# A change to a kernel

A Trainium2 kernel in raw Bass. Each change is traced through the code before it is run; then its result is given, and at the end why.

## The inputs

From the reference program:

~~~python
kernel_name = 'mk_vit_tower_cls_d2_tok_img1024_r4_7c70e9'
~~~

The reference program's inputs, by name, type and shape:

~~~text
x: float32 [32, 3, 96, 96]
cls_tok: float32 [1, 1, 256]
L0_tok_W: float32 [256, 768]
L0_tok_b: float32 [256]
L0_tok_cls_token: float32 [1, 1, 256]
L0_tok_pos_embed: float32 [1, 37, 256]
L0_attn_Wq: float32 [256, 256]
L0_attn_Wk: float32 [256, 256]
L0_attn_Wv: float32 [256, 256]
L0_attn_Wo: float32 [256, 256]
L0_ffn_w_gate: float32 [8, 256]
L0_ffn_w_in: float32 [8, 1024, 256]
L0_ffn_w_out: float32 [8, 256, 1024]
L1_attn_Wq: float32 [256, 256]
L1_attn_bq: float32 [256]
L1_attn_Wk: float32 [256, 256]
L1_attn_bk: float32 [256]
L1_attn_Wv: float32 [128, 256]
L1_attn_bv: float32 [128]
L1_attn_Wqv: float32 [512, 256]
L1_attn_bqv: float32 [512]
L1_attn_Ws: float32 [1, 48]
L1_attn_bs: float32 [1]
L1_attn_Wf: float32 [256, 256]
L1_attn_bf: float32 [256]
L1_attn_Wr1: float32 [512, 256]
L1_attn_br1: float32 [512]
L1_attn_Wr2: float32 [256, 512]
L1_attn_br2: float32 [256]
L1_attn_g1: float32 [256]
L1_attn_b1: float32 [256]
L1_attn_g2: float32 [256]
L1_attn_b2: float32 [256]
L1_ffn_W_fc: float32 [1024, 256]
L1_ffn_ln_w: float32 [1024]
L1_ffn_ln_b: float32 [1024]
L1_ffn_W_proj: float32 [256, 1024]
~~~

## The kernel

This version passes the check below. Parts that the changes do not touch are left out, as marked.

~~~python
from contextlib import ExitStack
import numpy as np
import concourse.bass as bass
from concourse import mybir
F32 = mybir.dt.float32
F32R = mybir.dt.float32r
BF16 = mybir.dt.bfloat16
ALU = mybir.AluOpType
ACT = mybir.ActivationFunctionType
AX = mybir.AxisListType.X
B, IMG, PATCH, CIN = 32, 96, 16, 3
D, H, HD, E, HID = 256, 16, 16, 8, 1024
S = (IMG // PATCH) ** 2 + 2
G = 3
R = G * S
T = -(-B // G)
LAST_SKIP = (G * T - B) * S
P = 128
NP = CIN * PATCH * PATCH // P
DC = D // P
HC = HID // P
RK = 8
QK = 32
HF = H // 2
HQ = H // 4
VW = RK * HD
VE = VW + RK + 1
# ... lines 28 to 30 left out
SCALE = HD ** -0.5
CI, CH, CB, CT, CC, CS, CK, CM = np.cumsum([0, P, HF, G, E * E, HD, HD, 4]).tolist()
CE = CM + HF * S
CW = CE + 2
G1, B1, G2, B2, BQ, BK, BR1, LNB, BQV, WSQ = np.cumsum([0, 2, 2, 2, 2, 2, 2, 4, HC, 4]).tolist()
VC = WSQ + 1
TOK, POS, BV, BF, BR2, WSO, BS = np.cumsum([0, D, D, VW, D, D, HD]).tolist()
RW = BS + 1
# ... lines 39 to 45 stand in the diff
PV_GROUPS = [(0, 3), (3, 3), (6, 3), (9, 3), (12, 2), (14, 2)]
# ... lines 47 to 65 left out
def ends(x):
    return x.rearrange("p a (q d) -> p a q d", d=HD)[:, :, 0:4:3, :]
def place(h):
    f, i, j = h // HF, h % HF // HQ, h % HQ
    return i * HF + f * HQ + j
def zero(t):
    return isinstance(t, int) and t == 0
def since(eng, sem, value):
    if not isinstance(value, int) or value > 0:
        eng.wait_ge(sem, value)
def vit_tower(nc, x_tiles, consts, vectors, rows, w_a, w_c, wqv, w_in, w_out, fc, proj, lnw, out):
    with ExitStack() as ctx:
        def sb(name, shape, dt=F32):
            return ctx.enter_context(nc.sbuf_tensor(name, shape, dt))
        def sems(names):
            return [ctx.enter_context(nc.semaphore(n)) for n in names.split()]
        cst = sb("cst", [P, CW])
# ... lines 83 to 85 left out
        raw = sb("raw", [P, C_END])
        wa = sb("wa", [P, 2, A_END], F32R)
        wc = sb("wc", [P, 2, SPLIT], F32R)
# ... lines 89 to 95 left out
        p_exp = sb("p_exp", [P, H, R])
        pt = sb("pt", [P, H, R])
        k_exp = sb("k_exp", [P, 2, HQ, R])
        q_exp = sb("q_exp", [P, 2, G, R + S])
        sc = sb("sc", [P, H, S])
        o1 = sb("o1", [P, H, VE])
        v1 = sb("v1", [P, VE])
        xth = [sb(f"xth{i}", [P, DC, R], F32R) for i in range(3)]
        xtl = [sb(f"xtl{i}", [P, DC, R], F32R) for i in range(3)]
        xn = sb("xn", [P, D])
        att = sb("att", [P, D])
# ... lines 107 to 110 left out
        y2 = sb("y2", [P, DC, R])
# ... lines 112 to 118 stand in the diff
        wq = sb("wq", [P, 4 * D])
        ones = sb("ones", [P, P])
# ... lines 121 to 127 stand in the diff
        cb = sb("cb", [P, H])
        vtab = sb("vtab", [P, VW + RK])
        mx = sb("mx", [P, 3, H * RK])
        mr = sb("mr", [P, 3, H])
# ... lines 132 to 137 left out
        qk_rows = raw[:, T * D:(T + 2) * D]
# ... lines 139 to 159 left out
        bk = [ctx.enter_context(nc.psum_tensor(f"bank{i}", [P, 512], F32)) for i in range(3)]
        score = ctx.enter_context(nc.psum_tensor("score", [P, 2, 512], F32))
        tb = [ctx.enter_context(nc.psum_tensor(f"tb{i}", [P, 512], F32)) for i in range(2)]
        bz = ctx.enter_context(nc.psum_tensor("bz", [P, 512], F32))
        bk2 = lambda i: score[:, i, :]
        wp_in = sems("wp0_in wp1_in wp2_in")
        wqkv_in = sems("wqkv0_in wqkv1_in")
        cst_in, vec_in, row_in, rest_in, wo_in, wc_in, wqv_in, x_in, expert_in, fc_in, proj_in, lnw_in, stored = sems(
            "cst_in vec_in row_in rest_in wo_in wc_in wqv_in x_in expert_in fc_in proj_in lnw_in stored")
        init, table, wa_hi, wa_lo, wc_split, x_split, prep, prep_mm = sems(
            "init table wa_hi wa_lo wc_split x_split prep prep_mm")
        patch_mm, embedded, qk_mm, qkv_mm, roped_parts, roped, v0_ready, qkT_mm = sems(
# ... lines 172 to 178 stand in the diff
        qk1_mm, v1_mm, qk1_out, qkT1_mm, v1_ready, pv1_mm, pv1_out, mix_step, mix_exp, x1_kept = sems(
            "qk1_mm v1_mm qk1_out qkT1_mm v1_ready pv1_mm pv1_out mix_step mix_exp x1_kept")
        wf_mm, r2_ready, h_r2, wr1_mm, wr1_out, r1T_mm, relu_32, wr2_mm, res1 = sems(
            "wf_mm r2_ready h_r2 wr1_mm wr1_out r1T_mm relu_32 wr2_mm res1")
        tern, tern_mm, fc_mm, gelu, g_stat, g_rstd, gT_mm, gT_hi, gT_lo, bw_ready, lnw_split, pw_ready, centred = sems(
            "tern tern_mm fc_mm gelu g_stat g_rstd gT_mm gT_hi gT_lo bw_ready lnw_split pw_ready centred")
        proj_mm, hb_ready, done = sems("proj_mm hb_ready done")
# ... lines 186 to 188 left out
        def turn_place(name):
            mm, hi, lo = sems(f"{name}_mm {name}_hi {name}_lo")
# ... lines 191 to 193 left out
        tA, t1, t2, t3, t4, tD = (turn_place(n) for n in ("xT", "c1T", "c2T", "attT", "c3T", "dT"))
        oT_hi, oT_lo = sems("oT_hi oT_lo")
# ... lines 196 to 199 left out
        def _(sp):
# ... lines 201 to 240 left out
            sp.dma_start(out[B * S - (R - LAST_SKIP):B * S, :], h[LAST_SKIP:R, T - 1, :]).then_inc(stored, 16)
            sp.wait_ge(stored, 16 * T)
        @block.gpsimd
        def _(gp):
            gp.memset(half[:], -0.5).then_inc(init, 1)
# ... lines 246 to 254 stand in the diff
                since(gp, patch_mm, t)
# ... lines 256 to 258 left out
                gp.tensor_tensor(xs[:, 1, :], x_raw[:], xs[:, 0, :].bitcast(F32), ALU.subtract).then_inc(x_split, 1)
# ... lines 260 to 404 left out
        def _(act):
# ... lines 406 to 413 left out
            def two(x):
                return x.rearrange("p (c r) -> p c r", c=DC)
# ... lines 416 to 441 left out
            def softmax_exp(n, batches=range(G)):
                act.wait_ge(shifted, 2 * n + 2)
                since(act, pt_mm, 4 * n)
                for b in batches:
                    act.activation(p_exp[0:R, :, b * S:(b + 1) * S], sc[0:R], ACT.Exp,
                                   bias=cst[0:R, CB + b:CB + b + 1], scale=SCALE).then_inc(exps, 1)
            def pt_out(n, free, groups):
                for g in groups:
                    act.wait_ge(pt_mm, 4 * n + g + 1)
                    if g == 0:
# ... lines 452 to 482 stand in the diff
            a1_v(1)
            a1_q(1)
            expert_hi(1)
            with act.Fori(2, E) as t:
# ... lines 487 to 494 left out
            def c1_gate(t):
                act.wait_ge(gate_step, GS * t + 2)
                act.activation(gl[0:R, 3, :], gl[0:R, 0, :], ACT.Exp, bias=gl[0:R, 1, 0:1]).then_inc(gate_exp, 1)
            def c2_x(t, chunks):
                if zero(t):
                    act.wait_ge(oT_lo, T)
# ... lines 501 to 510 stand in the diff
                act.activation(r_rows[0:R], bz[0:R, :], ACT.Copy).then_inc(wr1_out, 1)
            def c2_q(t, halves):
                act.wait_ge(qkT1_mm, 2 * t + 1)
                for f in halves:
                    act.activation(qd(f), tb[0][:, f * R:(f + 1) * R].rearrange("p (b s) -> p b s", b=G),
                                   ACT.Identity, bias=vec[:, BQ + f:BQ + f + 1]).then_inc(q_ready, 1)
# ... lines 517 to 521 left out
            def c2_pv(t, groups):
                if zero(t):
                    act.wait_ge(qkT_mm, 2 * T)
                for g in groups:
                    h0, k = PV_GROUPS[g]
                    act.wait_ge(pv1_mm, 6 * t + g + 1)
                    if g == 0:
                        since(act, mix_step, MS * t)
                    act.activation(o1[0:R, h0:h0 + k, :],
                                   score[0:R, g % 2, 0:k * VE].rearrange("p (h d) -> p h d", h=k), ACT.Copy).then_inc(pv1_out, 1)
# ... lines 532 to 548 left out
            def c1_scale(t, experts):
                if zero(t):
                    act.wait_ge(pv0_mm, T)
                for e in experts:
# ... lines 553 to 555 left out
                    act.activation(scaled[0:R, e % 4, :], bk[1 + e // 2 % 2][0:R, (e % 2) * D:(e % 2 + 1) * D], ACT.Copy,
                                   scale=gl[0:R, 7, e:e + 1]).then_inc(moe_scaled, 1)
            def c_step(i):
# ... lines 559 to 562 left out
                c1_scale(i - 1, (0, 1))
# ... lines 564 to 570 stand in the diff
                c2_pv(i - 3, (5,))
# ... lines 572 to 612 left out
            def d2_hi(t, halves=(0, 1)):
                if zero(t):
                    act.wait_ge(moe_mm, 4 * T)
                for q in halves:
# ... lines 617 to 619 left out
                    act.activation(gth[:, 4 * q:4 * q + 4, :], score[:, q, 0:4 * R].rearrange("p (c r) -> p c r", c=4),
                                   ACT.Copy).then_inc(gT_hi, 1)
            def d_step(i, first, last):
# ... lines 623 to 626 left out
                    d1_gelu(i - 2)
# ... lines 628 to 651 stand in the diff
            tern_sum(1)
# ... lines 653 to 657 left out
            c1_gate(1)
# ... lines 659 to 665 stand in the diff
            c1_x(2)
            c1_scale(1, (7,))
            softmax_exp(0 + T, (0, 1, 2))
# ... lines 669 to 674 left out
            c1_scale(2, (0, 1))
# ... lines 676 to 682 stand in the diff
            c2_pv(0, (5,))
# ... lines 684 to 695 left out
            c1_scale(3, (0, 1))
# ... lines 697 to 703 stand in the diff
            c2_pv(1, (5,))
# ... lines 705 to 723 left out
            c1_scale(10, (0, 1))
# ... lines 725 to 731 stand in the diff
            c2_pv(8, (5,))
# ... lines 733 to 749 left out
# ... lines 750 to 756 stand in the diff
# ... lines 757 to 797 left out
        def _(dve):
# ... lines 799 to 809 left out
            def normed(n, src, dst, t, free):
                dve.wait_ge(n["rstd"], t + 1)
                since(dve, *free)
                V.tensor_scalar(dst, src, n["at"][0:R, 6:7], n["at"][0:R, 9:10], ALU.subtract, ALU.mult).then_inc(n["normed"], 1)
            def two(x):
                return x.rearrange("p (c r) -> p c r", c=DC)
            def turn_lo(tp, xh, xl, src, t):
                dve.wait_ge(tp["hi"], t + 1)
                V.tensor_tensor(xl[:], src, xh[:].bitcast(F32), ALU.subtract).then_inc(tp["lo"], 1)
# ... lines 819 to 825 stand in the diff
                V.tensor_tensor(wa[:, 1, a:b], raw[:, a:b], wa[:, 0, a:b].bitcast(F32), ALU.subtract).then_inc(wa_lo, 1)
            dve.wait_ge(x_split, 1)
            V.tensor_tensor(xs[:, 1, :], x_raw[:], xs[:, 0, :].bitcast(F32), ALU.subtract).then_inc(x_split, 1)
# ... lines 829 to 831 left out
            V.tensor_tensor(row[0:R, TOK:TOK + D], row[0:R, TOK:TOK + D], row[0:R, POS:POS + D], ALU.add).then_inc(table, 1)
# ... lines 833 to 868 left out
            def softmax_sub(n, halves=(0, 1)):
                dve.wait_ge(s_max, n + 1)
                since(dve, exps, 3 * n)
                for f in halves:
                    V.tensor_tensor(sc[0:R, f * HF:(f + 1) * HF, :], s[:, f],
                                    smax[0:R, f * HF:(f + 1) * HF].unsqueeze(2).broadcast_to([R, HF, S]),
                                    ALU.subtract).then_inc(shifted, 1)
            def a1_pt(n, groups):
                for g in groups:
                    dve.wait_ge(pt_mm, 4 * n + g + 1)
                    if g == 1:
# ... lines 880 to 895 stand in the diff
            def expert_lo(e):
                dve.wait_ge(we_hi, e + 1)
                V.tensor_tensor(we_l[:, :, e, :], bz[:].rearrange("p (m n) -> p m n", m=DC),
                                we_h[:, :, e, :].bitcast(F32), ALU.subtract).then_inc(we_lo, 1)
# ... lines 900 to 910 left out
# ... lines 911 to 917 stand in the diff
# ... lines 918 to 920 left out
                for c in range(DC):
                    V.tensor_tensor(tmp[:, c * VW:(c + 1) * VW].rearrange("p (r d) -> p r d", r=RK),
                                    wv[:, c, 0:VW].rearrange("p (r d) -> p r d", r=RK), wso.broadcast_to([P, RK, HD]),
                                    ALU.mult).then_inc(table, 1)
# ... lines 925 to 932 left out
                V.tensor_copy(vtab[:, 0:VW], row[:, BV:BV + VW]).then_inc(prep, 1)
                bl = tmp[:, 3 * VW:3 * VW + 4]
                V.tensor_scalar(bl, cst[:, CK:CK + 4], vec[:, WSQ:WSQ + 1], float(QK) ** -0.5, ALU.mult, ALU.mult).then_inc(table, 1)
                dve.wait_ge(table, 7)
                for c in range(4):
                    V.tensor_scalar(tmp[:, 3 * VW + 4 + 4 * c:3 * VW + 8 + 4 * c], bl, vec[:, BQV + c:BQV + c + 1], None,
# ... lines 939 to 955 stand in the diff
# ... lines 956 to 960 left out
# ... lines 961 to 973 stand in the diff
# ... lines 974 to 1020 left out
            def gate(t, k):
# ... lines 1022 to 1025 left out
                if k == 0:
                    dve.wait_ge(gate_mm, t + 1)
                else:
                    dve.wait_ge(gate_step, GS * t + k)
# ... lines 1030 to 1036 stand in the diff
                    ins = V.tensor_tensor(g8[0:R, 0], other, mine, ALU.subtract)
                elif k == 3:
                    ins = V.scalar_tensor_tensor(g8[0:R, 1], g8[0:R, 0], 0.0, before, ALU.is_equal, ALU.mult)
                elif k == 4:
                    ins = V.scalar_tensor_tensor(g8[0:R, 1], g8[0:R, 0], 0.0, g8[0:R, 1], ALU.is_gt, ALU.add)
                elif k == 5:
                    ins = V.tensor_reduce(g[:, 4, :], g8[0:R, 1], AX, ALU.add)
                elif k == 6:
                    dve.wait_ge(gate_exp, t + 1)
                    ins = V.scalar_tensor_tensor(g[:, 5, :], g[:, 4, :], 1.5, g[:, 3, :], ALU.is_lt, ALU.mult, accum_out=g[:, 6, 0:1])
                elif k == 7:
                    ins = V.reciprocal(g[:, 6, 1:2], g[:, 6, 0:1])
                else:
                    ins = V.tensor_scalar(g[:, 7, :], g[:, 5, :], g[:, 6, 1:2], None, ALU.mult)
# ... lines 1051 to 1053 left out
            def c2_k(t, halves):
                dve.wait_ge(qkT1_mm, 2 * t + 2)
                for f in halves:
                    kT = tb[1][:, f * R:(1 + f) * R].unsqueeze(1).broadcast_to([P, HQ, R])
# ... lines 1058 to 1069 stand in the diff
                c = mx[0:R, 0].rearrange("p (h r) -> p h r", h=H)
                ex = mx[0:R, 1].rearrange("p (h r) -> p h r", h=H)
                w = mx[0:R, 2].rearrange("p (h r) -> p h r", h=H)
                o = o1[0:R, :, 0:VW].rearrange("p h (r d) -> p h r d", r=RK)
# ... lines 1074 to 1078 left out
                if k == 0:
                    ins = V.reciprocal(rden, o1[0:R, :, VE - 1])
                elif k == 1:
                    ins = V.tensor_tensor(c, o1[0:R, :, VW:VW + RK], over(rden), ALU.mult)
                elif k == 2:
                    dve.wait_ge(v1_ready, 2 * t + 2)
                    ins = V.tensor_tensor(c, c, over(qvs[0:R, t, :]), ALU.add)
                elif k == 3:
                    ins = V.tensor_reduce(top, c, AX, ALU.max)
                elif k == 4:
                    ins = V.tensor_tensor(c, c, over(top), ALU.subtract)
# ... lines 1090 to 1100 left out
                elif k < 12:
                    n = RK >> (k - 9)
                    ins = V.tensor_tensor(o[:, :, 0:n], o[:, :, 0:n], o[:, :, n:2 * n], ALU.add)
                else:
                    since(dve, t3["mm"], t)
                    ins = V.tensor_tensor(att[0:R].rearrange("p (h d) -> p h d", h=H), o[:, :, 0], o[:, :, 1], ALU.add)
# ... lines 1107 to 1113 left out
            def c_step(i):
# ... lines 1115 to 1123 left out
                c3_sum(i - 4)
# ... lines 1125 to 1130 stand in the diff
                mix(i - 3, 0)
# ... lines 1132 to 1139 left out
                mix(i - 3, 5)
# ... lines 1141 to 1147 stand in the diff
                mix(i - 3, 7)
# ... lines 1149 to 1242 left out
                    d2_out(i - 3)
# ... lines 1244 to 1253 stand in the diff
            a1_embed(9)
# ... lines 1255 to 1258 left out
            a1_normed(9)
# ... lines 1260 to 1269 stand in the diff
            a1_embed(10)
# ... lines 1271 to 1274 left out
            a1_normed(10)
# ... lines 1276 to 1294 stand in the diff
            aggr(n1, 0)
# ... lines 1296 to 1330 left out
            gate(1, 6)
# ... lines 1332 to 1337 stand in the diff
            softmax_max(0 + T)
# ... lines 1339 to 1345 stand in the diff
            gate(2, 2)
# ... lines 1347 to 1356 left out
            gate(2, 6)
# ... lines 1358 to 1363 stand in the diff
            mix(0, 1)
# ... lines 1365 to 1370 left out
            mix(0, 5)
# ... lines 1372 to 1378 stand in the diff
            mix(0, 7)
# ... lines 1380 to 1397 left out
            c3_sum(0)
# ... lines 1399 to 1404 stand in the diff
            mix(1, 0)
# ... lines 1406 to 1413 left out
            mix(1, 5)
# ... lines 1415 to 1421 stand in the diff
            mix(1, 7)
# ... lines 1423 to 1441 left out
            c3_sum(7)
# ... lines 1443 to 1448 stand in the diff
            mix(8, 1)
# ... lines 1450 to 1453 left out
            softmax_max(9 + T)
# ... lines 1455 to 1461 stand in the diff
            mix(8, 7)
# ... lines 1463 to 1471 left out
            c3_sum(8)
# ... lines 1473 to 1478 stand in the diff
            mix(9, 1)
# ... lines 1480 to 1483 left out
            softmax_max(10 + T)
# ... lines 1485 to 1491 stand in the diff
            mix(9, 10)
# ... lines 1493 to 1557 left out
        def _(pe):
# ... lines 1559 to 1562 left out
            def product(dst, xh, xl, w, at, width, cols):
                a, b = cols
                for c in range(DC):
                    o = at + c * width
                    last = mm3(dst, xh[:, c, :], xl[:, c, :], w[:, 0, o + a:o + b], w[:, 1, o + a:o + b], c == 0, c == DC - 1)
                return last
# ... lines 1569 to 1594 left out
            def a1_qT(t):
                pe.wait_ge(roped, t + 1)
                since(pe, pt_odd, 2 * t)
                turned(tb[1][:, 0:2 * R], rq[:, 0:D]).then_inc(qkT_mm, 1)
            def a1_kT(t):
                pe.wait_ge(roped, t + 1)
# ... lines 1601 to 1607 stand in the diff
                    for i in range(2):
                        pe.matmul(score[0:R, i, 0:HF * S], idb[0:R, 0:R], cmask[0:R], start=True, stop=False)
                for f in range(2):
                    for b in range(G):
# ... lines 1612 to 1619 left out
            def turn_p(n, before=None, groups=range(4)):
# ... lines 1621 to 1623 left out
                for g in groups:
# ... lines 1625 to 1630 left out
                    last.then_inc(pt_mm, 1)
            def a2_pv(t):
                pe.wait_ge(pt_even, 2 * t + 2)
                pe.wait_ge(pt_odd, 2 * t + 2)
                pe.wait_ge(v0_ready, t + 1)
                for c in range(DC):
# ... lines 1637 to 1648 stand in the diff
                product(tb[0][0:R, 0:D], xth[1], xtl[1], wa, A_O, D, (0, D)).then_inc(wo_mm, 1)
            def combine(e, m, chunks=range(HC)):
                if m == 0 and 0 in chunks:
                    pe.wait_ge(expert_in, 32 * e + 32)
                    since(pe, we_lo, e)
                for c in chunks:
                    last = pe.matmul(bz[:, m * D:(m + 1) * D], ebuf[:, 0, c * D + m * P:c * D + (m + 1) * P],
# ... lines 1656 to 1662 stand in the diff
            pe.wait_ge(wa_lo, 5)
            a1_qk(0)
            a1_v(0)
            combine(0, 0, (0, 1, 2, 3))
# ... lines 1667 to 1673 left out
            def prep_qv():
# ... lines 1675 to 1681 left out
                pe.matmul(bz[:, 2 * H:3 * H], ones[:], pre[:, 3 * VW + 4:3 * VW + 20], start=True, stop=True).then_inc(prep_mm, 1)
            def a1_turn(t, groups=range(4)):
                turn_p(t, (res0, t), groups)
            def a_step(t):
                scores(t - 1, True)
                a1_x(t)
# ... lines 1688 to 1695 stand in the diff
                a1_patch(t + 1)
# ... lines 1697 to 1713 left out
            def c1_x(t):
                if zero(t):
                    pe.wait_ge(tA["lo"], T)
                elif isinstance(t, int):
                    pe.wait_ge(gate_step, GS * (t - 1) + 1)
                turn(t1, bk[0][:, 0:2 * R], xn, n1["normed"], t)
            def c1_gate(t):
# ... lines 1721 to 1727 stand in the diff
                    pe.wait_ge(k_ready, 2 * T)
                    pe.wait_ge(v0_ready, T)
                for p in pairs:
                    since(pe, moe_scaled, E * t + 2 * (p - 1))
                    for c in range(DC):
                        last = mm3(bk[1 + p % 2][0:R, :], xth[0][:, c, :], xtl[0][:, c, :],
                                   we_h[:, c, 2 * p:2 * p + 2, :].rearrange("p e d -> p (e d)"),
                                   we_l[:, c, 2 * p:2 * p + 2, :].rearrange("p e d -> p (e d)"), c == 0, c == DC - 1)
                    last.then_inc(moe_mm, 1)
            def c2_x(t):
                if zero(t):
# ... lines 1739 to 1762 stand in the diff
                pe.wait_ge(v1_ready, 2 * t + 2)
                turn_p(t + T, None, groups)
            def c2_pv(t, groups):
                pe.wait_ge(pt_even, 2 * (t + T) + 2)
                pe.wait_ge(pt_odd, 2 * (t + T) + 2)
                pe.wait_ge(v1_ready, 2 * t + 2)
                for g in groups:
                    h0, k = PV_GROUPS[g]
                    if g >= 2:
                        pe.wait_ge(pv1_out, 6 * t + g - 1)
                    for i in range(k):
                        last = pe.matmul(score[0:R, g % 2, i * VE:(i + 1) * VE], pt[0:R, place(h0 + i), :], v1[0:R, :],
                                         start=True, stop=True)
                    last.then_inc(pv1_mm, 1)
# ... lines 1777 to 1799 left out
            def c_step(i):
# ... lines 1801 to 1804 left out
# ... lines 1805 to 1821 stand in the diff
# ... lines 1822 to 1927 left out
# ... lines 1928 to 1933 stand in the diff
            c1_x(2)
# ... lines 1935 to 1941 stand in the diff
            c2_turn_p(0, (2, 3))
            c2_x(1)
# ... lines 1944 to 1958 stand in the diff
# ... lines 1959 to 1962 left out
            c2_pv(1, (2, 3))
# ... lines 1964 to 1980 stand in the diff
            c1_moe(4, (1,))
# ... lines 1982 to 1989 left out
# ... lines 1990 to 2004 stand in the diff
# ... lines 2005 to 2008 left out
# ... lines 2009 to 2021 stand in the diff
# ... lines 2022 to 2049 left out
def lay_out(i):
# ... lines 2051 to 2053 left out
    def chunks(w, c):
        return w.reshape(c, P, -1).transpose(1, 0, 2).reshape(P, -1)
# ... lines 2056 to 2068 left out
    ws = a["L1_attn_Ws"].reshape(-1)
    for at, v in ((BV, a["L1_attn_bv"]), (BF, a["L1_attn_bf"]), (BR2, a["L1_attn_br2"]), (WSO, ws[QK:]), (BS, a["L1_attn_bs"])):
        rows[:, at:at + v.size] = v
    vectors = np.concatenate(
        [column(a["L1_attn_g1"], 2), column(a["L1_attn_b1"], 2), column(a["L1_attn_g2"], 2), column(a["L1_attn_b2"], 2),
         column(a["L1_attn_bq"], 2), column(a["L1_attn_bk"], 2), column(a["L1_attn_br1"], 4), column(a["L1_ffn_ln_b"], HC),
         column(a["L1_attn_bqv"], 4), np.tile(ws[:QK], 4)[:, None]], 1)
# ... lines 2076 to 2084 stand in the diff
        "w_a": w_a, "w_c": w_c, "wqv": chunks(a["L1_attn_Wqv"], 4),
        "w_in": a["L0_ffn_w_in"].reshape(E, P, HC * D), "w_out": a["L0_ffn_w_out"].transpose(0, 2, 1).reshape(E, P, HC * D),
        "fc": chunks(a["L1_ffn_W_fc"].T, DC), "proj": chunks(a["L1_ffn_W_proj"].T, HC),
        "lnw": np.broadcast_to(a["L1_ffn_ln_w"], (R, HID)),
# ... lines 2089 to 2099 left out
~~~

## The check

Each version is built for the chip and then run in the instruction-level simulator with its race detector on. The run must end, and the outputs must be finite and agree with the reference within bounds. A version can fail by a data race, a semaphore race, a deadlock, NaN or inf, wrong values, a read of memory that it has not written, or a refusal by the build. The simulator fills memory that was never written with NaN and refuses most reads of bytes that still belong to an earlier tile.

## Change 1, to the kernel above

~~~diff
--- before.py
+++ after.py
@@ -39,7 +39,9 @@
 A_P, A_QKV, A_O, A_END = np.cumsum([0, NP * D, DC * 3 * D, DC * D]).tolist()
 W_PARTS = [(A_P + i * 2 * D, A_P + (i + 1) * 2 * D) for i in range(3)] + [(A_QKV + i * 3 * D, A_QKV + (i + 1) * 3 * D) for i in range(2)] + [(A_O, A_END)]
 W2 = VW + RK + H
-C_QK, C_V, C_G, C_F, C_R1, C_R2, C_END = np.cumsum([0, DC * 2 * D, DC * W2, DC * E, DC * D, DC * 2 * D, 4 * D]).tolist()
+WQ = D + VW + RK
+W4 = 2 * D + W2
+C_QK, C_G, C_F, C_R1, C_R2, C_END = np.cumsum([0, DC * W4, DC * E, DC * D, DC * 2 * D, 4 * D]).tolist()
 SPLIT = C_F + C_R2 - C_R1
 C_R1S = C_F
 CHUNK = SPLIT // E
@@ -112,7 +114,6 @@
         attT = sb("attT", [P, DC, R])
         scaled = sb("scaled", [P, 4, D])
         v0 = scaled[:, 0:2, :].rearrange("p a (b x) -> p (a b) x", x=4 * HD)
-        hsum = scaled[:, 2, 0:4 * HD]
         idb = sb("idb", [P, P], BF16)
         cmask = sb("cmask", [P, HF * S], BF16)
         half = sb("half", [P, 1])
@@ -121,7 +122,8 @@
         ones_r = sb("ones_r", [P, R], F32R)
         small = sb("small", [P, 6 * 20])
         smax = sb("smax", [P, H])
-        rinv0 = att[:, 0:2 * R]
+        psum_rows = sb("psum_rows", [P, 2, H])
+        inside = sb("inside", [P, G])
         gl = sb("gl", [P, 8, E])
         g8 = sb("g8", [P, 2, E, E])
         qvs = sb("qvs", [P, T, H])
@@ -172,7 +174,8 @@
             "patch_mm embedded qk_mm qkv_mm roped_parts roped v0_ready qkT_mm")
         q_ready, k_ready, s_mm, s_max, shifted, exps, pt_mm, pt_even, pt_odd = sems(
             "q_ready k_ready s_mm s_max shifted exps pt_mm pt_even pt_odd")
-        pv0_mm, rinv0_ready, o_ready, wo_mm, res0 = sems("pv0_mm rinv0_ready o_ready wo_mm res0")
+        pv0_mm, wo_mm, res0 = sems("pv0_mm wo_mm res0")
+        dense, summed, inverted, scaled_rows = sems("dense summed inverted scaled_rows")
         combined, we_hi, we_lo = sems("combined we_hi we_lo")
         gate_mm, gate_step, gate_exp, moe_mm, moe_scaled, moe_acc = sems(
             "gate_mm gate_step gate_exp moe_mm moe_scaled moe_acc")
@@ -246,9 +249,6 @@
             gp.memset(ones[:], 1.0).then_inc(init, 1)
             gp.memset(q_exp[:], 0.0).then_inc(init, 1)
             gp.memset(v0, 0.0).then_inc(init, 1)
-            gp.memset(hsum, 0.0).then_inc(init, 1)
-            gp.wait_ge(init, 5)
-            gp.memset(ends(hsum.unsqueeze(1)), 1.0).then_inc(init, 1)
             gp.memset(v1[:], 1.0).then_inc(init, 1)
             def split_x(t):
                 gp.wait_ge(x_in, 16 * (t + 1))
@@ -452,31 +452,44 @@
                         since(act, *free)
                     act.activation(pt[0:R, 4 * g:4 * g + 4, :], tb[g % 2][0:R, 0:4 * R].rearrange("p (h r) -> p h r", h=4),
                                    ACT.Copy).then_inc(pt_odd if g % 2 else pt_even, 1)
+            def a2_exp(n):
+                act.wait_ge(shifted, 2 * n + 2)
+                act.activation(sc[0:R], sc[0:R], ACT.Exp, scale=SCALE).then_inc(dense, 1)
+            def a2_wide(n, batches=range(G)):
+                act.wait_ge(scaled_rows, n + 1)
+                since(act, pt_mm, 4 * n)
+                for b in batches:
+                    act.activation(p_exp[0:R, :, b * S:(b + 1) * S], sc[0:R], ACT.Copy,
+                                   scale=inside[0:R, b:b + 1]).then_inc(exps, 1)
             def a2_o(t):
-                act.wait_ge(o_ready, t + 1)
+                act.wait_ge(pv0_mm, t + 1)
                 since(act, wo_mm, t)
-                act.activation(xth[1][:], y2[:], ACT.Copy).then_inc(oT_hi, 1)
+                act.activation(xth[1][:], two(score[:, 0, 0:2 * R]), ACT.Copy).then_inc(oT_hi, 1)
             def expert_hi(e):
                 act.wait_ge(combined, e + 1)
                 act.activation(we_h[:, :, e, :], bz[:].rearrange("p (m n) -> p m n", m=DC), ACT.Copy).then_inc(we_hi, 1)
-            act.wait_ge(init, 7)
+            act.wait_ge(init, 5)
             act.wait_ge(cst_in, 16)
             act.wait_ge(vec_in, 16)
             a1_x(0)
+            act.activation(inside[0:R], cst[0:R, CB:CB + G], ACT.Exp).then_inc(init, 1)
             a1_v(0)
             def a1_pt(t, groups):
                 pt_out(t, (pv0_mm, t), groups)
             def a_step(t):
                 a1_x(t)
-                softmax_exp(t - 1)
+                a2_exp(t - 1)
+                a2_wide(t - 1)
                 a1_pt(t - 1, (0, 2))
                 expert_hi(t)
                 a1_v(t)
                 a1_q(t)
                 a2_o(t - 1)
             a1_q(0)
-            softmax_exp(0)
+            a2_exp(0)
             expert_hi(0)
+            act.wait_ge(init, 6)
+            a2_wide(0)
             a1_pt(0, (0, 2))
             a1_x(1)
             a2_o(0)
@@ -501,10 +514,14 @@
                 affine(t2, aff2, y2, two(tb[0][:, 0:2 * R]), G1, B1, t, chunks)
             def c2_hi(t):
                 affine_hi(t2, aff2, y2, xth[1], t, (wo_mm, T) if zero(t) else (v1_mm, t))
-            def c2_rows(t):
-                act.wait_ge(qk1_mm, t + 1)
+            def c2_rows(t, parts):
                 since(act, qkT1_mm, 2 * t)
-                act.activation(qk_rows[0:R], tb[1][0:R, :], ACT.Copy).then_inc(qk1_out, 1)
+                if 0 in parts:
+                    act.wait_ge(qk1_mm, t + 1)
+                    act.activation(qk_rows[0:R, 0:D], tb[1][0:R, 0:D], ACT.Copy).then_inc(qk1_out, 1)
+                if 1 in parts:
+                    act.wait_ge(v1_mm, t + 1)
+                    act.activation(qk_rows[0:R, D:2 * D], tb[0][0:R, 0:D], ACT.Copy).then_inc(qk1_out, 1)
             def c3_rows(t):
                 act.wait_ge(wr1_mm, t + 1)
                 since(act, r1T_mm, t)
@@ -564,7 +581,7 @@
                 c2_pv(i - 3, (2,))
                 c1_scale(i - 1, (2,))
                 c2_pv(i - 3, (3,))
-                c2_rows(i - 2)
+                c2_rows(i - 2, (0, 1))
                 c2_pv(i - 3, (4,))
                 c1_scale(i - 1, (3, 4))
                 c2_q(i - 2, (0, 1))
@@ -628,24 +645,28 @@
                 if on[1]:
                     d1(i - 1)
             a1_x(8)
-            softmax_exp(7, (0, 1, 2))
+            a2_exp(7)
+            a2_wide(7, (0, 1, 2))
             a1_pt(7, (0, 2))
             a1_v(8)
             a1_q(8, (0, 1))
             a2_o(7)
             a1_x(9)
-            softmax_exp(8, (0, 1, 2))
+            a2_exp(8)
+            a2_wide(8, (0, 1, 2))
             a1_pt(8, (0, 2))
             a1_v(9)
             a1_q(9, (0, 1))
             a2_o(8)
             a1_x(10)
-            softmax_exp(9, (0, 1, 2))
+            a2_exp(9)
+            a2_wide(9, (0, 1, 2))
             a1_pt(9, (0, 2))
             a1_v(10)
             a1_q(10, (0, 1))
             a2_o(9)
-            softmax_exp(10, (0, 1, 2))
+            a2_exp(10)
+            a2_wide(10, (0, 1, 2))
             a1_pt(10, (0, 2))
             a2_o(10)
             tern_sum(0)
@@ -659,7 +680,7 @@
             c2_x(0, (0, 1))
             c2_hi(0)
             c1_scale(1, (0, 1, 2))
-            c2_rows(0)
+            c2_rows(0, (0, 1))
             c1_scale(1, (3, 4))
             c2_q(0, (0, 1))
             c1_scale(1, (5, 6))
@@ -676,7 +697,7 @@
             c2_pv(0, (2,))
             c1_scale(2, (2,))
             c2_pv(0, (3,))
-            c2_rows(1)
+            c2_rows(1, (0, 1))
             c2_pv(0, (4,))
             c1_scale(2, (3, 4))
             c2_q(1, (0, 1))
@@ -697,7 +718,7 @@
             c2_pv(1, (2,))
             c1_scale(3, (2,))
             c2_pv(1, (3,))
-            c2_rows(2)
+            c2_rows(2, (0, 1))
             c2_pv(1, (4,))
             c1_scale(3, (3, 4))
             c2_q(2, (0, 1))
@@ -725,7 +746,7 @@
             c2_pv(8, (2,))
             c1_scale(10, (2,))
             c2_pv(8, (3,))
-            c2_rows(9)
+            c2_rows(9, (0, 1))
             c2_pv(8, (4,))
             c1_scale(10, (3, 4))
             c2_q(9, (0, 1))
@@ -750,7 +771,7 @@
             c3_att(8)
             c2_hi(10)
             c2_pv(9, (2, 3))
-            c2_rows(10)
+            c2_rows(10, (0, 1))
             c2_pv(9, (4,))
             c2_q(10, (0, 1))
             c2_pv(9, (5,))
@@ -819,7 +840,7 @@
             def affine_lo(tp, y, xh, xl, t):
                 dve.wait_ge(tp["hi"], t + 1)
                 V.tensor_tensor(xl[:], y[:], xh[:].bitcast(F32), ALU.subtract).then_inc(tp["lo"], 1)
-            dve.wait_ge(init, 7)
+            dve.wait_ge(init, 5)
             def weights_lo(i):
                 a, b = W_PARTS[i]
                 dve.wait_ge(wa_hi, i + 1)
@@ -880,16 +901,20 @@
                         since(dve, pv0_mm, n)
                     V.tensor_copy(pt[0:R, 4 * g:4 * g + 4, :],
                                   tb[1][0:R, 0:4 * R].rearrange("p (h r) -> p h r", h=4)).then_inc(pt_odd, 1)
-            def a2_recip(t):
-                dve.wait_ge(pv0_mm, t + 1)
-                V.reciprocal(rinv0, score[:, 0, 2 * R:4 * R]).then_inc(rinv0_ready, 1)
-            def a2_o(t):
-                dve.wait_ge(rinv0_ready, t + 1)
-                since(dve, oT_lo, t)
-                V.tensor_tensor(y2[:], two(score[:, 0, 0:2 * R]), two(rinv0), ALU.mult).then_inc(o_ready, 1)
+            def a2_norm(n, k):
+                if k == 0:
+                    dve.wait_ge(dense, n + 1)
+                    V.tensor_reduce(psum_rows[0:R, 0], sc[0:R], AX, ALU.add).then_inc(summed, 1)
+                elif k == 1:
+                    dve.wait_ge(summed, n + 1)
+                    V.reciprocal(psum_rows[0:R, 1], psum_rows[0:R, 0]).then_inc(inverted, 1)
+                else:
+                    dve.wait_ge(inverted, n + 1)
+                    V.tensor_tensor(sc[0:R], sc[0:R], psum_rows[0:R, 1].unsqueeze(2).broadcast_to([R, H, S]),
+                                    ALU.mult).then_inc(scaled_rows, 1)
             def a2_lo(t):
                 dve.wait_ge(oT_hi, t + 1)
-                V.tensor_tensor(xtl[1][:], y2[:], xth[1][:].bitcast(F32), ALU.subtract).then_inc(oT_lo, 1)
+                V.tensor_tensor(xtl[1][:], two(score[:, 0, 0:2 * R]), xth[1][:].bitcast(F32), ALU.subtract).then_inc(oT_lo, 1)
             def a2_res(t):
                 dve.wait_ge(wo_mm, t + 1)
                 V.tensor_tensor(h[0:R, t, :], tb[0][0:R, 0:D], h[0:R, t, :], ALU.add).then_inc(res0, 1)
@@ -911,7 +936,8 @@
             dve.wait_ge(cst_in, 16)
             V.tensor_copy(idb[:], ident).then_inc(table, 1)
             V.tensor_copy(cmask[:], cst[:, CM:CE]).then_inc(table, 1)
-            wv = raw[:, C_V:C_G].rearrange("p (c n) -> p c n", c=DC)
+            wv = raw[:, C_QK:C_G].rearrange("p (c n) -> p c n", c=DC)[:, :, D:WQ]
+            ws = raw[:, C_QK:C_G].rearrange("p (c n) -> p c n", c=DC)[:, :, WQ + D:W4]
             tmp = pre
             wso = row[:, WSO:WSO + HD].unsqueeze(1)
             def prep_products():
@@ -939,17 +965,18 @@
                                     ALU.mult).then_inc(table, 1)
             def prep_out():
                 dve.wait_ge(prep_mm, 1)
-                V.tensor_copy(wv[:, :, VW + RK:W2], bz[:, 0:2 * H].rearrange("p (c h) -> p c h", c=DC)).then_inc(prep, 1)
+                V.tensor_copy(ws, bz[:, 0:2 * H].rearrange("p (c h) -> p c h", c=DC)).then_inc(prep, 1)
                 V.tensor_scalar(cb[:], bz[:, 2 * H:3 * H], row[:, BS:BS + 1], None, ALU.add).then_inc(prep, 1)
             def a_step(t):
                 softmax_max(t - 1)
                 softmax_sub(t - 1)
                 a1_x(t)
+                a2_norm(t - 1, 0)
+                a2_norm(t - 1, 1)
+                a2_norm(t - 1, 2)
                 a1_rope(t)
                 a1_pt(t - 1, (1, 3))
                 expert_lo(t)
-                a2_recip(t - 1)
-                a2_o(t - 1)
                 a1_k(t, (0,))
                 a2_lo(t - 1)
                 a1_k(t, (1,))
@@ -961,13 +988,14 @@
             softmax_max(0)
             softmax_sub(0)
             expert_lo(0)
+            a2_norm(0, 0)
+            a2_norm(0, 1)
+            a2_norm(0, 2)
             prep_products()
             a1_moments(1)
             a1_pt(0, (1, 3))
             a1_normed(1)
             a1_x(1)
-            a2_recip(0)
-            a2_o(0)
             a1_rope(1)
             a2_lo(0)
             a1_k(1, (0, 1))
@@ -1030,7 +1058,7 @@
                 if k == 8:
                     since(dve, moe_scaled, E * t)
                 if k == 0:
-                    ins = V.tensor_copy(g[:, 0, :], bk[0][0:R, 256:256 + E])
+                    ins = V.tensor_reduce(g[:, 0, :], bk[0][0:R, 256:256 + 2 * E].rearrange("p (a e) -> p e a", a=2), AX, ALU.add)
                 elif k == 1:
                     ins = V.tensor_reduce(g[:, 1, 0:1], g[:, 0, :], AX, ALU.max, negate=True)
                 elif k == 2:
@@ -1058,12 +1086,13 @@
                     V.scalar_tensor_tensor(k_exp[:, f], kT, vec[:, BK + f:BK + f + 1], hmask,
                                            ALU.add, ALU.mult).then_inc(k_ready, 1)
             def c2_v(t, parts=(0, 1)):
-                dve.wait_ge(v1_mm, t + 1)
-                since(dve, pv1_mm, 6 * t)
                 if 0 in parts:
-                    V.tensor_tensor(v1[0:R, 0:VE - 1], tb[0][0:R, 2 * R:2 * R + VE - 1], vtab[0:R], ALU.add).then_inc(v1_ready, 1)
+                    dve.wait_ge(qk1_mm, t + 1)
+                    since(dve, pv1_mm, 6 * t)
+                    V.tensor_tensor(v1[0:R, 0:VE - 1], tb[1][0:R, D:WQ], vtab[0:R], ALU.add).then_inc(v1_ready, 1)
                 if 1 in parts:
-                    V.tensor_tensor(qvs[0:R, t, :], tb[0][0:R, 2 * R + VE - 1:2 * R + W2], cb[0:R], ALU.add).then_inc(v1_ready, 1)
+                    dve.wait_ge(v1_mm, t + 1)
+                    V.tensor_tensor(qvs[0:R, t, :], tb[0][0:R, D:D + H], cb[0:R], ALU.add).then_inc(v1_ready, 1)
             def mix(t, k):
                 def over(x):
                     return x.unsqueeze(2).broadcast_to([R, H, RK])
@@ -1125,6 +1154,7 @@
                 c3_stats(i - 4)
                 aggr(n4, i - 4)
                 plus_eps(n4, i - 4)
+                c2_v(i - 2)
                 c1_normed(i)
                 c3_normed(i - 4)
                 c2_k(i - 2, (0, 1))
@@ -1141,7 +1171,6 @@
                 mix(i - 3, 6)
                 gate(i, 0)
                 gate(i, 1)
-                c2_v(i - 2)
                 c2_stats(i - 1)
                 c2_aggr(i - 1)
                 c2_eps(i - 1)
@@ -1244,10 +1273,11 @@
             softmax_max(7)
             softmax_sub(7, (0, 1))
             a1_x(8)
+            a2_norm(7, 0)
+            a2_norm(7, 1)
+            a2_norm(7, 2)
             a1_rope(8, (0, 1, 2))
             a1_pt(7, (1, 3))
-            a2_recip(7)
-            a2_o(7)
             a1_k(8, (0,))
             a2_lo(7)
             a1_k(8, (1,))
@@ -1260,10 +1290,11 @@
             softmax_max(8)
             softmax_sub(8, (0, 1))
             a1_x(9)
+            a2_norm(8, 0)
+            a2_norm(8, 1)
+            a2_norm(8, 2)
             a1_rope(9, (0, 1, 2))
             a1_pt(8, (1, 3))
-            a2_recip(8)
-            a2_o(8)
             a1_k(9, (0,))
             a2_lo(8)
             a1_k(9, (1,))
@@ -1276,19 +1307,21 @@
             softmax_max(9)
             softmax_sub(9, (0, 1))
             a1_x(10)
+            a2_norm(9, 0)
+            a2_norm(9, 1)
+            a2_norm(9, 2)
             a1_rope(10, (0, 1, 2))
             a1_pt(9, (1, 3))
-            a2_recip(9)
-            a2_o(9)
             a1_k(10, (0,))
             a2_lo(9)
             a1_k(10, (1,))
             a2_res(9)
             softmax_max(10)
             softmax_sub(10, (0, 1))
+            a2_norm(10, 0)
+            a2_norm(10, 1)
+            a2_norm(10, 2)
             a1_pt(10, (1, 3))
-            a2_recip(10)
-            a2_o(10)
             a2_lo(10)
             a2_res(10)
             c1_stats(0)
@@ -1332,6 +1365,7 @@
             gate(1, 7)
             gate(1, 8)
             c2_x(0)
+            c2_v(0, (0, 1))
             c1_normed(2)
             c2_k(0, (0, 1))
             c1_x(2)
@@ -1339,7 +1373,6 @@
             softmax_sub(0 + T, (0, 1))
             gate(2, 0)
             gate(2, 1)
-            c2_v(0, (0, 1))
             c2_stats(1)
             c2_aggr(1)
             c2_eps(1, (0, 1))
@@ -1358,6 +1391,7 @@
             gate(2, 7)
             gate(2, 8)
             c2_x(1)
+            c2_v(1, (0, 1))
             c1_normed(3)
             c2_k(1, (0, 1))
             mix(0, 0)
@@ -1372,7 +1406,6 @@
             mix(0, 6)
             gate(3, 0)
             gate(3, 1)
-            c2_v(1, (0, 1))
             c2_stats(2)
             c2_aggr(2)
             c2_eps(2, (0, 1))
@@ -1399,6 +1432,7 @@
             c3_stats(0)
             aggr(n4, 0)
             plus_eps(n4, 0)
+            c2_v(2, (0, 1))
             c1_normed(4)
             c3_normed(0)
             c2_k(2, (0, 1))
@@ -1415,7 +1449,6 @@
             mix(1, 6)
             gate(4, 0)
             gate(4, 1)
-            c2_v(2, (0, 1))
             c2_stats(3)
             c2_aggr(3)
             c2_eps(3, (0, 1))
@@ -1443,6 +1476,7 @@
             c3_stats(7)
             aggr(n4, 7)
             plus_eps(n4, 7)
+            c2_v(9, (0, 1))
             c3_normed(7)
             c2_k(9, (0, 1))
             mix(8, 0)
@@ -1455,7 +1489,6 @@
             softmax_sub(9 + T, (0, 1))
             mix(8, 5)
             mix(8, 6)
-            c2_v(9, (0, 1))
             c2_stats(10)
             c2_aggr(10)
             c2_eps(10, (0, 1))
@@ -1473,6 +1506,7 @@
             c3_stats(8)
             aggr(n4, 8)
             plus_eps(n4, 8)
+            c2_v(10, (0, 1))
             c3_normed(8)
             c2_k(10, (0, 1))
             mix(9, 0)
@@ -1485,7 +1519,6 @@
             softmax_sub(10 + T, (0, 1))
             mix(9, 5)
             mix(9, 6)
-            c2_v(10, (0, 1))
             mix(9, 7)
             mix(9, 8)
             mix(9, 9)
@@ -1601,7 +1634,7 @@
                 turned(bk[1][:, 0:2 * R], rq[:, D:2 * D]).then_inc(qkT_mm, 1)
             def scores(n, causal):
                 if causal:
-                    since(pe, o_ready, n)
+                    since(pe, oT_lo, n)
                 pe.wait_ge(q_ready, 2 * n + 2)
                 pe.wait_ge(k_ready, 2 * n + 2)
                 if causal:
@@ -1637,12 +1670,8 @@
                     for e in range(2):
                         for j in range(4):
                             m = 4 * c + j
-                            pe.matmul(score[32 * j:32 * j + 32, 0, c * R:(c + 1) * R], v0[0:R, m, e * 2 * HD:(e + 1) * 2 * HD],
+                            last = pe.matmul(score[32 * j:32 * j + 32, 0, c * R:(c + 1) * R], v0[0:R, m, e * 2 * HD:(e + 1) * 2 * HD],
                                       pt[0:R, place(2 * m + e), :], start=(e == 0), stop=(e == 1))
-                for e in range(2):
-                    for j in range(4):
-                        last = pe.matmul(score[32 * j:32 * j + 32, 0, 2 * R:4 * R], hsum[0:R, e * 2 * HD:(e + 1) * 2 * HD],
-                                         pt[0:R, place(2 * j + e):place(2 * j + e) + HQ + 1:HQ, :], start=(e == 0), stop=(e == 1))
                 last.then_inc(pv0_mm, 1)
             def a2_wo(t):
                 pe.wait_ge(oT_lo, t + 1)
@@ -1656,7 +1685,7 @@
                                      ebuf[:, 1, c * D:(c + 1) * D], start=(c == 0), stop=(c == HC - 1))
                 if m == DC - 1 and HC - 1 in chunks:
                     last.then_inc(combined, 1)
-            pe.wait_ge(init, 7)
+            pe.wait_ge(init, 5)
             a1_patch(0)
             pe.wait_ge(cst_in, 16)
             a1_x(0)
@@ -1688,8 +1717,9 @@
                 combine(t, 0)
                 a1_qk(t)
                 a1_v(t)
+                combine(t, 1, (0, 1, 2, 3))
                 a1_turn(t - 1)
-                combine(t, 1)
+                combine(t, 1, (4, 5, 6, 7))
                 a2_pv(t - 1)
                 a1_qT(t)
                 a1_kT(t)
@@ -1721,7 +1751,12 @@
                 if zero(t):
                     pe.wait_ge(wc_split, 2 * E)
                 pe.wait_ge(t1["lo"], t + 1)
-                product(bk[0][0:R, 256:256 + E], xth[0], xtl[0], wc, C_G, E, (0, E)).then_inc(gate_mm, 1)
+                for c in range(DC):
+                    pe.matmul(bk[0][0:R, 256:256 + 2 * E].rearrange("p (a e) -> p a e", a=2), xth[0][:, c, :],
+                              wc[:, :, C_G + c * E:C_G + (c + 1) * E], start=(c == 0), stop=False)
+                    last = pe.matmul(bk[0][0:R, 256:256 + E], xtl[0][:, c, :], wc[:, 0, C_G + c * E:C_G + (c + 1) * E],
+                                     start=False, stop=(c == DC - 1))
+                last.then_inc(gate_mm, 1)
             def c1_moe(t, pairs):
                 if zero(t):
                     pe.wait_ge(we_lo, E)
@@ -1739,24 +1774,26 @@
                     pe.wait_ge(tern, 3)
                     pe.wait_ge(res0, T)
                 since(pe, pt_even, 2 * (t + T))
-                since(pe, pt_odd, 2 * (t + T))
                 pe.wait_ge(n2["normed"], 2 * t + 1)
                 turned(tb[0][:, 0:2 * R], x2).then_inc(t2["mm"], 1)
             def c2_qk(t):
                 pe.wait_ge(t2["lo"], t + 1)
-                product(tb[1][0:R, :], xth[1], xtl[1], wc, C_QK, 2 * D, (0, 2 * D)).then_inc(qk1_mm, 1)
+                since(pe, pt_odd, 2 * (t + T))
+                product(tb[1][0:R, 0:WQ], xth[1], xtl[1], wc, C_QK, W4, (0, WQ)).then_inc(qk1_mm, 1)
             def c2_v(t):
-                pe.wait_ge(q_ready, 2 * (t + T) + 2)
-                product(tb[0][0:R, 2 * R:2 * R + W2], xth[1], xtl[1], wc, C_V, W2, (0, W2)).then_inc(v1_mm, 1)
+                pe.wait_ge(t2["lo"], t + 1)
+                product(tb[0][0:R, 0:D + H], xth[1], xtl[1], wc, C_QK, W4, (WQ, W4)).then_inc(v1_mm, 1)
             def c2_qT(t):
-                pe.wait_ge(qk1_out, t + 1)
+                pe.wait_ge(qk1_out, 2 * t + 2)
+                pe.wait_ge(v1_ready, 2 * t + 2)
                 turned(tb[0][:, 0:2 * R], qk_rows[:, 0:D]).then_inc(qkT1_mm, 1)
             def c2_kT(t):
-                pe.wait_ge(qk1_out, t + 1)
+                pe.wait_ge(qk1_out, 2 * t + 2)
+                pe.wait_ge(v1_ready, 2 * t + 1)
                 turned(tb[1][:, 0:2 * R], qk_rows[:, D:2 * D]).then_inc(qkT1_mm, 1)
             def c2_scores(t):
                 if zero(t):
-                    pe.wait_ge(o_ready, T)
+                    pe.wait_ge(oT_lo, T)
                 since(pe, pv1_out, 6 * t)
                 scores(t + T, False)
             def c2_turn_p(t, groups):
@@ -1805,17 +1842,17 @@
                 c3_wf(i - 4)
                 c2_qk(i - 2)
                 c2_pv(i - 3, (4,))
+                c2_v(i - 2)
+                c2_pv(i - 3, (5,))
                 c1_moe(i - 1, (2,))
                 c2_qT(i - 2)
                 c2_kT(i - 2)
-                c2_pv(i - 3, (5,))
                 c1_x(i)
                 c3_x(i - 4)
                 c1_moe(i - 1, (3,))
                 c2_scores(i - 2)
                 c3_r1(i - 4)
                 c1_gate(i)
-                c2_v(i - 2)
                 c3_r1T(i - 4)
                 c1_moe(i, (0,))
                 c2_turn_p(i - 2, (0, 1))
@@ -1928,6 +1965,7 @@
             c1_moe(1, (0, 1))
             c2_x(0)
             c2_qk(0)
+            c2_v(0)
             c1_moe(1, (2,))
             c2_qT(0)
             c2_kT(0)
@@ -1935,7 +1973,6 @@
             c1_moe(1, (3,))
             c2_scores(0)
             c1_gate(2)
-            c2_v(0)
             c1_moe(2, (0,))
             c2_turn_p(0, (0, 1))
             c1_moe(2, (1,))
@@ -1944,15 +1981,15 @@
             c2_pv(0, (0, 1, 2, 3))
             c2_qk(1)
             c2_pv(0, (4,))
+            c2_v(1)
+            c2_pv(0, (5,))
             c1_moe(2, (2,))
             c2_qT(1)
             c2_kT(1)
-            c2_pv(0, (5,))
             c1_x(3)
             c1_moe(2, (3,))
             c2_scores(1)
             c1_gate(3)
-            c2_v(1)
             c1_moe(3, (0,))
             c2_turn_p(1, (0, 1))
             c1_moe(3, (1,))
@@ -1964,17 +2001,17 @@
             c3_wf(0)
             c2_qk(2)
             c2_pv(1, (4,))
+            c2_v(2)
+            c2_pv(1, (5,))
             c1_moe(3, (2,))
             c2_qT(2)
             c2_kT(2)
-            c2_pv(1, (5,))
             c1_x(4)
             c3_x(0)
             c1_moe(3, (3,))
             c2_scores(2)
             c3_r1(0)
             c1_gate(4)
-            c2_v(2)
             c3_r1T(0)
             c1_moe(4, (0,))
             c2_turn_p(2, (0, 1))
@@ -1990,15 +2027,15 @@
             c3_wf(7)
             c2_qk(9)
             c2_pv(8, (4,))
+            c2_v(9)
+            c2_pv(8, (5,))
             c1_moe(10, (2,))
             c2_qT(9)
             c2_kT(9)
-            c2_pv(8, (5,))
             c3_x(7)
             c1_moe(10, (3,))
             c2_scores(9)
             c3_r1(7)
-            c2_v(9)
             c3_r1T(7)
             c2_turn_p(9, (0, 1, 2, 3))
             c3_r2(7)
@@ -2009,13 +2046,13 @@
             c3_wf(8)
             c2_qk(10)
             c2_pv(9, (4,))
+            c2_v(10)
+            c2_pv(9, (5,))
             c2_qT(10)
             c2_kT(10)
-            c2_pv(9, (5,))
             c3_x(8)
             c2_scores(10)
             c3_r1(8)
-            c2_v(10)
             c3_r1T(8)
             c2_turn_p(10, (0, 1, 2, 3))
             c3_r2(8)
@@ -2076,9 +2113,9 @@
     w_a = np.concatenate(
         [chunks(a["L0_tok_W"].T, NP), chunks(np.concatenate([a["L0_attn_Wq"].T, a["L0_attn_Wk"].T, a["L0_attn_Wv"].T], 1), DC),
          chunks(a["L0_attn_Wo"].T, DC)], 1)
-    wv = np.concatenate([a["L1_attn_Wv"].T, np.zeros((D, W2 - VW), f)], 1)
+    wide = np.concatenate([a["L1_attn_Wq"].T, a["L1_attn_Wv"].T, np.zeros((D, RK), f), a["L1_attn_Wk"].T, np.zeros((D, H), f)], 1)
     w_c = np.concatenate(
-        [chunks(np.concatenate([a["L1_attn_Wq"].T, a["L1_attn_Wk"].T], 1), DC), chunks(wv, DC), chunks(a["L0_ffn_w_gate"].T, DC),
+        [chunks(wide, DC), chunks(a["L0_ffn_w_gate"].T, DC),
          chunks(a["L1_attn_Wf"].T, DC), chunks(a["L1_attn_Wr1"].T, DC), chunks(a["L1_attn_Wr2"].T, 4)], 1)
     return {
         "x_tiles": xt.reshape(T, P, NP * R), "consts": constants(), "vectors": vectors, "rows": rows,
~~~

### Trace

**1. The hunks, in order.**
- Constants: `WQ` = 392, `W4` = 664; `C_V` goes, `C_G` = 1328.
- `hsum` and `rinv0` removed; `psum_rows` and `inside` added.
- Semaphores: `rinv0_ready`, `o_ready` out; `dense`, `summed`, `inverted`, `scaled_rows` in.
- GpSimd: two `init` increments removed.
- ACT: `a2_exp` (in place on `sc`), `a2_wide` (`sc` to `p_exp`), `a2_o` reads `score[:, 0]`; `init` waits 5 and 6; `inside` written.
- ACT `c2_rows`: q from `tb[1]`, k from `tb[0]`, two `qk1_out` increments; call sites updated.
- DVE: `init` 5; `a2_norm` replaces `a2_recip`/`a2_o`; `a2_lo` reads `score[:, 0]`.
- DVE: `wv`, `ws` views of `raw`; `gate` k=0 reduces two halves of `bk[0]`.
- DVE `c2_v`: reads `tb[1][D:WQ]` and `tb[0][D:D+H]`, moved earlier.
- PE: `scores` waits on `oT_lo`; `hsum` matmuls removed; `init` 5; `combine` split; `c1_gate` rewritten.
- PE: `c2_x` loses its `pt_odd` wait to `c2_qk`; `c2_v`, `c2_qT`, `c2_kT`, `c2_scores` waits changed; `c2_v`, `c2_pv(.., (5,))` moved earlier.
- Host: `wide` weight layout.

**2. Layout.** VW = 128, VE = 137, W2 = 152, R = 114. The old sum was 1024 + 304 = 1328 and the new one is 2 × 664 = 1328, so `C_G`, `SPLIT` and `CHUNK` are unchanged. Per chunk: Wq 0:256, Wv 256:384, zeros 384:392, Wk 392:648, zeros 648:664. `wv` = 256:392, and `ws` = `WQ + D:W4` = 648:664. Both match. Matmul outputs of 392 and 272 columns fit one bank. DVE `c2_v` reads `D:WQ`, 136 columns, equal to `VE - 1`.

**3. `init`.** GpSimd increments for `half`, `ones`, `q_exp`, `v0`, `v1` give 5. The old total had two more, which agrees with the old 7. ACT's increment comes after its own `wait_ge(init, 5)`, so value 5 comes from GpSimd only and 6 from the `inside` write only. `inside` is written after `cst_in` and first read after `wait_ge(init, 6)`. Closed.

**4. The `sc` chain, n = 0, 5, 10.** `softmax_sub` raises `shifted` to 2n+2 (2, 12, 22). `a2_exp` waits for that and raises `dense` to n+1. `a2_norm` goes `dense`, `summed`, `inverted`, `scaled_rows`, each n+1, each waited on. `a2_wide` waits for `scaled_rows` n+1 and `pt_mm` 4n, and adds 3 to `exps`. The next `softmax_sub` waits for `exps` 3(n+1). `psum_rows` is rewritten at n+1 only behind `dense`, which lies behind `exps` and hence `scaled_rows`. After n = 10, `exps` = 33 = 3T, which phase C expects. Is there a cycle? ACT blocks in `a2_wide(t-1)` until DVE has run `a1_x(t)` and `a2_norm`. ACT has issued `a1_x(t)` and `a2_exp` by then, so no printed wait loops back. The bodies of `a1_x` are left out.

**5. `score[:, 0]` in phase A.** PE `a2_pv` writes, then `pv0_mm` t+1, ACT copies, `oT_hi` t+1, DVE subtracts, `oT_lo` t+1, and `scores(t+1)` waits `since(pe, oT_lo, n)`. The readers are serial and the next writer follows both. `c2_scores(0)` waits for `oT_lo` T = 11. The removed blocks took `rinv0_ready` and `o_ready` waits and `since(dve, oT_lo, t)`, which guarded `y2`. These lines no longer use `y2` in phase A.

**6. `c1_gate`.** The first matmul has `start=True` and writes 16 columns. For c = 0 the `xtl` product adds onto columns 256:264, and for c = 1 both add. The Trainium skill, "PSUM — Partial Sum Buffer", says a first matmul clears the bank's bits and sets those of its own columns, and later ones add where set. The sum over `a` then gives hi·hi + lo·hi + hi·lo. The DVE reduce has one PSUM input, behind `gate_mm`. The Trainium skill does not say whether an `F32R` matmul takes a three-dimensional moving operand; the printed lines show no breach.

**7. `tb[0]` writers in phase C.** PE `c2_v(t)` now writes 0:272, over the `c2_x` transposes at 0:228. It waits for `t2["lo"]` t+1. `affine_lo` follows `tp["hi"]`, which derives from `y2`, itself read out of `tb[0]`; the `affine` bodies are left out. `c2_qT` waits for `qk1_out` 2t+2 and `v1_ready` 2t+2, which covers both readers of `tb[0]`. `c2_kT` overwrites `tb[1]` after `qk1_out` 2t+2 and `v1_ready` 2t+1, covering both of its readers. For t = 10 the values are 22, 22 and 21, and all are reached.

**8. The moved `pt_odd` wait.** `tb[0]` holds groups 0 and 2, counted by `pt_even`, which `c2_x` keeps. `tb[1]` is first rewritten by `c2_qk`, which now waits for `pt_odd` 2(t+T): 22 at t = 0, 42 at t = 10. Covered.

**9. Deadlock through the moved `c2_v`?** DVE `c2_v(t)` needs `pv1_mm` 6t, so PE `c2_pv(t-1, (5,))` must precede `c2_qT(t)`. It now does, in `c_step` and in every unrolled step. `c2_pv(.., (5,))` needs `pv1_out` 6(t-1)+4, from ACT group 3, issued before `c2_rows`. ACT `c2_rows(t)` needs `v1_mm` t+1, and PE `c2_v(t)` needs only `t2["lo"]`. DVE `c1_normed(i)` now sits behind `c2_v`, and PE `c1_x(i)` comes after `c2_kT`. No cycle in the printed lines.

**10. Readers of `tb[1]` and `tb[0]`: two engines in one bank?** In the passing version ACT alone read `tb[1]` after `qk1_mm`, and DVE read `tb[0]` later. Now, for t = 0:
- ACT: `act.wait_ge(qk1_mm, t + 1)`, then reads `tb[1][0:R, 0:D]`.
- DVE: `dve.wait_ge(qk1_mm, t + 1)`, then reads `tb[1][0:R, D:WQ]`. `since(dve, pv1_mm, 0)` emits nothing.

Both are released by `qk1_mm` = 1. DVE never waits on `qk1_out`, and ACT never waits on `v1_ready`. The instruction before it on DVE, `c2_x(0)`, precedes `qk1_mm`. The instruction before it on ACT, `c1_scale(1, (0, 1, 2))`, waits at most on the gate, `moe_mm` and `moe_acc`, which precede DVE `c2_v(0)`. Each `tb` tensor is 512 fp32 wide, one bank, and both reads cover partitions 0:114. The same page says two engines in one bank and quadrant collide, reads against reads included, even on disjoint columns.

**11. The same on `tb[0]`.** ACT reads 0:256 and DVE reads 256:272, both behind `v1_mm` t+1 only. For t ≥ 1, `pv1_mm` 6t needs `pv1_out` 6t-2, which ACT issues before `c2_rows(t)`. That delays DVE but does not order it after the `c2_rows` copies. At t = 5 and t = 10 the `tb[0]` pair is still unordered.

**12. Weighing.** Layout, counts and arithmetic hold, and phase A is ordered. The first fault is in phase C at t = 0: ScalarE and VectorE read bank `tb[1]` with nothing between them, then `tb[0]` likewise. The missing order is structural, although overlap in time depends on the schedule. A build refusal of the gate matmul would come earlier but is not shown by any printed line. The forecast is a PSUM bank conflict reported as a data race.

Verdict before the run: it fails with a data race (chance of passing: 25 in 100).

### Result

The version failed with a data race.

~~~text
PsumBankConflict: PSUM bank conflict (core 0): Activation READ(tb1) and the earlier DVE READ(tb1) both use PSUM bank 6, partitions 0-31, and nothing orders them: the earlier instruction is DVE instruction #305 and engine Activation is only synchronized with DVE instructions through #304.
Prior Instruction I-2220 : DVE TensorTensor wait:S[qk1_mm]>=1 out=[dt.float32@v1_set:[[137, 114], [1, 136]]] in=[dt.float32@tb1_set+256:[[512, 114], [1, 136]], dt.float32@vtab_set:[[136, 114], [1, 136]]] op=AluOpType.add  update:S[v1_ready]++1
Current Instruction I-956 : ACT Activation wait:S[qk1_mm]>=1 out=[dt.float32@raw_set+2816:[[3904, 114], [1, 256]]] in=[dt.float32@tb1_set:[[512, 114], [1, 256]], 0, 1, 0] func=ActivationFunctionType.Copy  update:S[qk1_out]++1
~~~

## Trying a fix

Steps 10 and 11 found this. Prior I-2220, DVE #305, reads `tb1` from column 256; current I-956, ACT, reads columns 0 to 255. Both wait only for `qk1_mm` 1. DVE must wait for `qk1_out`: 2t+1 before `tb[1]`, 2t+2 before `tb[0]`.

~~~diff
--- before.py
+++ after.py
@@ -1088,9 +1088,9 @@
             def c2_v(t, parts=(0, 1)):
                 if 0 in parts:
-                    dve.wait_ge(qk1_mm, t + 1)
+                    dve.wait_ge(qk1_out, 2 * t + 1)
                     since(dve, pv1_mm, 6 * t)
                     V.tensor_tensor(v1[0:R, 0:VE - 1], tb[1][0:R, D:WQ], vtab[0:R], ALU.add).then_inc(v1_ready, 1)
                 if 1 in parts:
-                    dve.wait_ge(v1_mm, t + 1)
+                    dve.wait_ge(qk1_out, 2 * t + 2)
                     V.tensor_tensor(qvs[0:R, t, :], tb[0][0:R, D:D + H], cb[0:R], ALU.add).then_inc(v1_ready, 1)
             def mix(t, k):
~~~

Each ACT copy waits for its product, so `qk1_out` gives DVE both the data and a free bank; ACT may read `tb[0]` while DVE reads `tb[1]`. A deadlock is unlikely: `c2_k` soon waits for the same copies through `qkT1_mm`, and PE `c2_v` needs neither DVE read. The main risk is a later fault that this stop hid, in left-out orders or in the values of the new weight layout. Chance of passing: 77 in 100.

The patched version passed the check.

The run confirms that the two waits cure the fault, and nothing later failed in simulation (not run on a chip). What it removes is the overlap of the ACT and DVE reads of one bank, which is the fault itself; each DVE read now also waits for whatever ACT has queued before its copy. The cause says "DVE must wait for `qk1_out`", but the reverse order on `tb[1]`, ACT waiting for `v1_ready` 2t+1, would also separate that pair; no run tested it. No run tested the `tb[0]` wait alone.

## Why change 1 failed

The deciding rule is in the Trainium skill, "PSUM — Partial Sum Buffer": two engines in one bank and quadrant at once collide, reads included. Before the change, DVE `c2_v` read `tb[0]` while `c2_rows` took q and k from `tb[1]`, so no bank had both readers. That page reports an error status and mostly wrong data for readers that overlap (not run on a chip).

The trace in hindsight. Step 10 decided it, and step 11's `tb[0]` pair is closed in the patched version. Step 6's doubt over the three-dimensional `F32R` operand is settled for the build: both versions were built, and the patched one matched the reference in simulation. Steps 4, 7 and 10 rested partly on left-out bodies (`a1_x`, `affine`, `c1_scale` waits), and step 9 judged the printed lines alone; the patched version leaves those bodies as they were and passes, so the checker finds no cycle or race there.

To carry over. When a change packs outputs for two engines into one PSUM bank, check that, where they share a quadrant, one read is ordered after the other's completion, by a direct wait or through a chain of waits; a shared wait on the matmul alone leaves them unordered, even on disjoint columns.
